# A change to a kernel

A Trainium2 kernel in Tile for eight cores. Each change is traced through the code before it is run; then its result is given, and at the end why.

## The inputs

From the reference program:

~~~python
kernel_name = 'mk_flamingo_gated_d2_seqx_r4_914268'
~~~

The reference program's inputs, by name, type and shape, before any split over the cores:

~~~text
x: bfloat16 [8, 512, 256]
ctx_1024: bfloat16 [8, 1601, 256]
g_xattn: bfloat16 [2]
g_ffn: bfloat16 [2]
L0_xattn_Wv: bfloat16 [256, 256]
L0_xattn_Wk: bfloat16 [256, 256]
L0_xattn_Wq: bfloat16 [256, 256]
L0_xattn_Wo: bfloat16 [256, 256]
L0_xattn_bo: bfloat16 [256]
L0_ffn_Wr: bfloat16 [256, 4]
L0_ffn_br: bfloat16 [4]
L0_ffn_We1: bfloat16 [4, 256, 1024]
L0_ffn_be1: bfloat16 [4, 1024]
L0_ffn_We2: bfloat16 [4, 1024, 256]
L0_ffn_be2: bfloat16 [4, 256]
L1_xattn_Q_weight: bfloat16 [256, 256]
L1_xattn_K_weight: bfloat16 [256, 256]
L1_xattn_V_weight: bfloat16 [256, 256]
L1_xattn_Q_A: bfloat16 [16, 256]
L1_xattn_Q_B: bfloat16 [256, 16]
L1_xattn_K_A: bfloat16 [16, 256]
L1_xattn_K_B: bfloat16 [256, 16]
L1_xattn_V_A: bfloat16 [16, 256]
L1_xattn_V_B: bfloat16 [256, 16]
L1_xattn_O_weight: bfloat16 [256, 256]
L1_ffn_gamma: bfloat16 [256]
L1_ffn_beta: bfloat16 [256]
L1_ffn_w_q: bfloat16 [2048, 256]
L1_ffn_keys: bfloat16 [8, 64, 2, 128]
L1_ffn_key_in: bfloat16 [4096, 256]
L1_ffn_key_out: bfloat16 [4096, 256]
~~~

## The kernel

This version passes the check below. Parts that the changes do not touch are left out, as marked.

~~~python
from contextlib import ExitStack
import ml_dtypes
import numpy as np
import concourse.bass as bass
import concourse.tile as tile
from concourse import mybir
from concourse.kernels.custom_comms.mesh import tile_mesh_allgather_device
F32 = mybir.dt.float32
BF = mybir.dt.bfloat16
I32 = mybir.dt.int32
ALU = mybir.AluOpType
ACTF = mybir.ActivationFunctionType
AX = mybir.AxisListType
P = 128
S = 512
D = 256
NK = 1601
KT = 13
KLAST = NK - 12 * P
H = 16
NB = 4
LN_EPS = 1e-5
GROUPS = [list(range(8))]
SAFE = 60.0
SLOT_NS = 1000
CH = [(0, 512), (512, 512), (1024, 512), (1536, NK - 1536)]
def input_shard_spec():
    ax = ("core_a", "core_b", "hbm")
    return {"x": (ax, None, None), "ctx_1024": (ax, None, None)}
def kernel(tc, ins, outs):
    nc = tc.nc
    V, A, G, T = nc.vector, nc.scalar, nc.gpsimd, nc.tensor
    out = outs[0]
    def kn(kt):
        return P if kt < 12 else KLAST
    def inline(arr, name):
        return nc.inline_tensor(arr, name=name)[:, :]
    with ExitStack() as top:
        const = top.enter_context(tc.sbuf_pool(name="const", bufs=1))
        small = top.enter_context(tc.sbuf_pool(name="small", bufs=4))
        def ctile(shape, dt, name, pool=const):
            return pool.tile(shape, dt, name=name, tag=name)
# ... lines 43 to 54 left out
        G.memset(neghalf[:], -0.5)
        zz = ctile([P, P], BF, "zz")
        G.memset(zz[:], 0.0)
        idx64 = ctile([P, 1, 64], I32, "idx64")
        iohi = ctile([P, P, 2], BF, "iohi")
        with ExitStack() as ph1:
            w1 = ph1.enter_context(tc.sbuf_pool(name="w1", bufs=1))
            st0 = ph1.enter_context(tc.sbuf_pool(name="st0", bufs=1))
            def load_w(key, eng, pool=w1):
                t = ctile([P, 2, D], BF, "raw_" + key, pool)
                eng.dma_start(out=t[:], in_=ins[key][:, :].rearrange("(c p) d -> p c d", p=P))
                return t
            ctx = ctile([P, KT, D], BF, "ctx", st0)
            wk = load_w("L0_xattn_Wk", nc.scalar, st0)
            for k0 in (0, 4, 8):
                nc.sync.dma_start(out=ctx[:, k0 : k0 + 4, :], in_=ins["ctx_1024"][0, k0 * P : (k0 + 4) * P, :].rearrange("(t p) d -> p t d", p=P))
            wq = load_w("L0_xattn_Wq", nc.scalar, st0)
            nc.sync.dma_start(out=ctx[0:KLAST, 12, :], in_=ins["ctx_1024"][0, 12 * P : NK, :])
# ... lines 73 to 102 left out
            nc.sync.dma_start(out=iota4[:], in_=inline(np.tile(np.arange(4, dtype=np.float32), (P, 1)), "c_iota4"))
# ... lines 104 to 146 left out
            def stats(src, mv):
                st = small.tile([P, 6], F32, name="ln_st", tag="ln_st")
                V.bn_stats(out=st[:], in_=src)
                V.bn_aggr(out=mv, in_=st[:])
            def rstd(mv, n):
                ve = small.tile([P, n], F32, name="ln_ve", tag=f"ln_ve{n}")
                V.tensor_scalar(out=ve[:].unsqueeze(2), in0=mv, scalar1=LN_EPS, scalar2=None, op0=ALU.add)
                rs = small.tile([P, n], F32, name="ln_rs", tag=f"ln_rs{n}")
                G.tensor_tensor(out=rs[:], in0=ve[:], in1=neghalf[:, 0:n], op=ALU.pow)
                return rs
            def layernorm(src, dst):
                mv = small.tile([P, 1, 2], F32, name="ln_mv", tag="ln_mv")
                stats(src, mv[:, 0, :])
                rs = rstd(mv[:, :, 1:2], 1)
                V.tensor_scalar(out=dst, in0=src, scalar1=mv[:, 0, 0:1], scalar2=rs[:], op0=ALU.subtract, op1=ALU.mult)
            def tview(tp):
                return tp.rearrange("p (dc oc) q -> p dc (oc q)", oc=2)
            big = ph1.enter_context(tc.sbuf_pool(name="big", bufs=2))
            ps_s = ph1.enter_context(tc.psum_pool(name="ps_s", bufs=2))
            ps_a = ph1.enter_context(tc.psum_pool(name="ps_a", bufs=1))
            ps_m = ph1.enter_context(tc.psum_pool(name="ps_m", bufs=3))
            order = ExitStack()
            order.enter_context(tc.manual_schedule(engines={mybir.EngineType.PE, mybir.EngineType.Activation}))
            def mm_ps():
                return ps_m.tile([P, 512], F32, name="mm", tag="mm")
            def tr_ps():
                return ps_m.tile([P, 8, P], BF, name="mmt", tag="mm")
            def sc_ps():
                return ps_s.tile([P, 2, 512], F32, name="sc", tag="sc")
            def acopy(out, in_):
                A.copy(out=out, in_=in_)
            def vcopy(out, in_):
                V.tensor_copy(out=out, in_=in_)
            def transpose_to(dst, src):
                tp = tr_ps()
                for c in range(2):
                    T.transpose(out=tp[:, c, :], in_=src[:, c * P : (c + 1) * P], identity=ident[:])
                V.tensor_copy(out=dst, in_=tp[:, 0:2, :])
            def wtrans(src):
                tp = tr_ps()
                for dc in range(2):
                    for oc in range(2):
                        T.transpose(out=tp[:, dc * 2 + oc, :], in_=src[:, oc, dc * P : (dc + 1) * P], identity=ident[:])
                return tp[:, 0:4, :]
            def padded(dst, tp, copy):
                for dc in range(2):
                    copy(out=dst[:, dc, :, 0:16], in_=tp[:, 2 * dc : 2 * dc + 2, :].rearrange("p o (h j) -> p (o h) j", j=16))
            xn4 = st0.tile([P, 4, D], BF, name="xn4")
            layernorm(x_sb[:, 0, :], xn4[:, 0, :])
            for k0 in range(0, KT, 4):
                G.memset(vv[:, k0 : min(k0 + 4, KT), :, 16:32], 0.0)
                G.memset(vv[:, k0 : min(k0 + 4, KT), :, 16:17], 1.0)
            G.iota(idx64[:], pattern=[[0, 1], [1, 64]], base=0, channel_multiplier=0)
            G.iota(iohi[:], pattern=[[1, P], [0, 2]], base=0, channel_multiplier=0, allow_small_or_imprecise_dtypes=True)
            def warm(n):
                wt = mm_ps()
                for _ in range(n):
                    T.matmul(out=wt[:], lhsT=zz[:], rhs=zz[:].unsqueeze(1).to_broadcast([P, 4, P]), start=True, stop=True)
            warm(13)
            def ctx_t(ci, copy):
                tp = tr_ps()
                for i, kt in enumerate(range(4 * ci, min(4 * ci + 4, KT))):
                    for c in range(2):
                        T.transpose(out=tp[:, c * 4 + i, 0 : kn(kt)], in_=ctx[0 : kn(kt), kt, c * P : (c + 1) * P], identity=ident[0 : kn(kt), 0 : kn(kt)])
                c0, n = CH[ci]
                copy(ctxT[:, :, c0 : c0 + n], tp.rearrange("p (c i) q -> p c (i q)", c=2)[:, :, 0:n])
            def k_mm(o, Gi, ci):
                c0, n = CH[ci]
                for c in range(2):
                    T.matmul(out=o, lhsT=wkT[:, c, 4 * Gi : 4 * Gi + 4, :].rearrange("p g j -> p (g j)"), rhs=ctxT[:, c, c0 : c0 + n], start=c == 0, stop=c == 1)
            def k_ev_v(out, in_):
                V.tensor_scalar(out=out, in0=in_, scalar1=aug[:], scalar2=None, op0=ALU.add)
            def k_ev_a(out, in_):
                A.activation(out=out, in_=in_, func=ACTF.Identity, bias=aug[:])
            qbd = {}
            def build_qbd(b):
                if b not in qbd:
                    qbd[b] = big.tile([P, 4, 256], BF, name="qbd", tag="qbd", bufs=2)
                for g in range(2):
                    V.tensor_scalar(out=qbd[b][:, :, g * P : (g + 1) * P], in0=qT[:, :, b * P : (b + 1) * P], scalar1=pmask[:, g : g + 1], scalar2=None, op0=ALU.mult)
# ... lines 227 to 236 left out
            for Gi in range(4):
                pk = mm_ps() if Gi < 2 else sc_ps()[:, 0, :]
                k_mm(pk[:, 0:512] if Gi < 2 else pk, Gi, 0)
                (k_ev_v if Gi % 2 else k_ev_a)(kT[:, Gi, 0:512], pk[:, 0:512] if Gi < 2 else pk)
            def q_rest(part):
                if part == 0:
                    mv3 = small.tile([P, 3, 2], F32, name="mv3", tag="mv3", bufs=1)
# ... lines 244 to 248 left out
                elif part == 1:
# ... lines 250 to 253 left out
                    vcopy(xnT[:].rearrange("p c (t q) -> p c t q", q=P)[:, :, 1:4, :], tq[:].rearrange("p (c t) q -> p c t q", c=2)[:, :, 1:4, :])
                else:
                    for Gi in (0, 1) if part == 2 else (2, 3):
                        pq = mm_ps()
                        for c in range(2):
# ... lines 259 to 262 left out
            flag = ctile([1, 1], I32, "flag", w1)
            def v_mm(k0):
                pv = mm_ps()
                k1 = min(k0 + 2, KT)
                for kt in range(k0, k1):
                    for c in range(2):
                        T.matmul(out=pv[0 : kn(kt), 256 * (kt - k0) : 256 * (kt - k0) + 256], lhsT=ctxT[:, c, kt * P : kt * P + kn(kt)], rhs=wvT[:, c, :], start=c == 0, stop=c == 1)
                n = kn(k1 - 1)
                A.copy(out=vv[0:n, k0:k1, :, 0:16], in_=pv[0:n, 0 : 256 * (k1 - k0)].rearrange("p (k h j) -> p k h j", h=H, j=16))
            def k_pair(ci, pr):
                for k in range(2):
                    pk = mm_ps()
                    k_mm(pk[:], 2 * pr + k, ci)
                    c0, n = CH[ci]
                    k_ev_v(kT[:, 2 * pr + k, c0 : c0 + n], pk[:])
            def k_last():
                pk = mm_ps()
                c0, n = CH[3]
                for Gi in range(4):
                    k_mm(pk[:, 128 * Gi : 128 * Gi + n], Gi, 3)
                k_ev_v(kT[:, :, c0 : c0 + n], pk.rearrange("p (g q) -> p g q", g=4)[:, :, 0:n])
            def k_absmax(ci):
                c0, n = CH[ci]
                V.tensor_reduce(out=kc[:, :, ci], in_=kT[:, :, c0 : c0 + n], axis=AX.X, op=ALU.max, apply_absolute_value=True)
            def guard_flag():
                V.tensor_reduce(out=kq[:, 0, :], in_=kc[:], axis=AX.X, op=ALU.max)
                pr4 = ctile([P, 4], F32, "pr4", w1)
                V.tensor_tensor(out=pr4[:], in0=kq[:, 0, :], in1=kq[:, 1, :], op=ALU.mult)
                pr16 = ctile([P, 4, 4], F32, "pr16", w1)
                V.tensor_tensor(out=pr16[:], in0=pr4[:].unsqueeze(2).to_broadcast([P, 4, 4]), in1=gmask[:].unsqueeze(1).to_broadcast([P, 4, 4]), op=ALU.mult)
                return pr16
            def guard_flag2(pr16):
                pg = mm_ps()
                T.matmul(out=pg[0:1, 0:16], lhsT=onesf[:], rhs=pr16[:].rearrange("p a b -> p (a b)"), start=True, stop=True)
                bmax = ctile([1, 1], F32, "bmax", w1)
                V.tensor_reduce(out=bmax[:], in_=pg[0:1, 0:16], axis=AX.X, op=ALU.max)
                V.tensor_scalar(out=flag[:], in0=bmax[:], scalar1=float(SAFE * 16.0), scalar2=None, op0=ALU.is_gt)
            def setup1():
# ... lines 301 to 331 left out
                v_mm(10)
                V.tensor_reduce(out=kq[:, 1, :], in_=qT[:], axis=AX.X, op=ALU.max, apply_absolute_value=True)
                pr16 = guard_flag()
                yield
# ... lines 336 to 339 left out
            def fallback(acc):
# ... lines 341 to 343 left out
                mx = small.tile([P, 256], F32, name="mx", tag="mx", bufs=1)
                mh = small.tile([P, 64], F32, name="mh", tag="mh", bufs=1)
                mz = st0.tile([P, 4, 4, 32], BF, name="mz", tag="mz", bufs=1)
                kg = big.tile([P, NK], BF, name="p1", tag="p1", bufs=1)
                qg = big.tile([P, P], BF, name="fq", tag="fq", bufs=1)
                V.memset(mz[:], 0.0)
                with tc.For_i(0, 4, 1) as Gi:
                    V.tensor_copy(out=kg[:], in_=kf[:, bass.ds(Gi * NK, NK)])
                    with tc.For_i(0, 4, 1) as t:
                        V.tensor_copy(out=qg[:], in_=qf[:, bass.ds(Gi * S + t * P, P)])
                        for g in range(4):
                            r = slice(32 * g, 32 * g + 17)
                            for ci, (c0, n) in enumerate(CH):
                                pm = mm_ps()
                                T.matmul(out=pm[:, 0:n], lhsT=qg[r, :], rhs=kg[r, c0 : c0 + n], start=True, stop=True, tile_position=(32 * g, 0))
                                V.tensor_reduce(out=mx[:, bass.ds(t * 64 + Gi * 16 + (g * 4 + ci), 1)], in_=pm[:, 0:n], axis=AX.X, op=ALU.max)
                V.tensor_reduce(out=mh[:], in_=mx[:].rearrange("p (h c) -> p h c", c=4), axis=AX.X, op=ALU.max, negate=True)
                for t in range(4):
                    V.tensor_copy(out=mz[:, :, :, 16], in_=mh[:, 16 * t : 16 * t + 16].rearrange("p (G g) -> p G g", g=4))
# ... lines 363 to 367 left out
                build_qbd(1)
                T.matmul(out=acc[:], lhsT=zz[:], rhs=zz[:].unsqueeze(1).to_broadcast([P, 4, P]), start=True, stop=False, skip_group_check=True)
                kg = big.tile([P, 4, P], BF, name="fk", tag="fk", bufs=1)
                vg = big.tile([P, H, 32], BF, name="fv", tag="fv", bufs=1)
                def tile_(kt, n, last):
# ... lines 373 to 376 left out
                    for u in range(2):
                        sc = sc_ps()
                        for j in range(2):
                            for k in range(2):
                                r = slice(64 * k, 64 * k + 64)
                                T.matmul(
                                    out=sc[0:n, k, 256 * j : 256 * j + 256], lhsT=kg[r, 2 * u + j, 0:n],
                                    rhs=qbd[0][r, 2 * u + j, :], start=True, stop=True, tile_position=(64 * k, 0),
                                )
                        pt = big.tile([P, 2, 2, 2, P], BF, name="pt", tag="pt", bufs=4)
                        A.activation(out=pt[0:n], in_=sc[0:n].rearrange("p k (j g q) -> p k j g q", g=2, q=P), func=ACTF.Exp, scale=1.0 / 16.0)
                        pts.append(pt)
                    for j in range(4):
                        for g in range(4):
                            T.matmul(
                                out=acc[32 * g : 32 * g + 32, j * P : (j + 1) * P],
                                lhsT=vg[0:n, 4 * j + g, :], rhs=pts[j // 2][0:n, g // 2, j % 2, g % 2, :],
                                start=False, stop=last, tile_position=(0, 32 * g), skip_group_check=True,
                            )
                with tc.For_i(0, 12, 1) as kt:
                    tile_(kt, P, False)
                tile_(12, KLAST, True)
            def setup2():
                tp = tr_ps()
# ... lines 401 to 425 left out
                for nm, raw in (("V", Vw), ("Q", Qw), ("K", Kw)):
# ... lines 427 to 429 left out
                    bT = w1.tile([16, 2, P], BF, name="bT" + nm)
# ... lines 431 to 434 left out
                    for c in range(2):
                        T.matmul(out=pe[:, c * D : (c + 1) * D], lhsT=bT[:, c, :], rhs=loraA[nm][:], start=True, stop=True)
                    V.tensor_tensor(out=e[:], in0=raw[:], in1=pe[:].rearrange("p (c d) -> p c d", c=2), op=ALU.add)
                    eff[nm] = e
# ... lines 439 to 446 left out
            def quad(t):
                sh = list(t.shape)
                if len(sh) == 4:
                    return t[:].rearrange("p c h j -> p (c h j)").rearrange("p (i d) -> p i d", d=D)
                return t[:].rearrange("p c s -> p (c s)").rearrange("p (i d) -> p i d", d=D)
            loads = []
            def prefetch3():
                spare = [big.tile([P, 4, D], BF, name=f"kin{i}", tag=f"kin{i}", bufs=1) for i in range(6)]
                bufs = [quad(wkT), quad(wqT), xn4[:], quad(xnT)] + [t[:] for t in spare]
                for i in range(12):
                    buf = bufs[i % len(bufs)]
                    if i < 8:
                        src = ins["L1_ffn_key_in"][:, :].rearrange("(p l) d -> p l d", l=32)[:, 4 * i : 4 * i + 4, :]
                    else:
                        src = ins["L1_ffn_w_q"][(i - 8) * 512 : (i - 7) * 512, :].rearrange("(b p) d -> p b d", p=P)
                    loads.append((buf, src))
                for buf, src in loads[: len(bufs)]:
                    nc.sync.dma_start(out=buf, in_=src)
# ... lines 465 to 468 left out
            def prefetch_out():
                src = ins["L1_ffn_key_out"][:, :].rearrange("(p l) d -> p l d", l=32)
                for i in range(4):
                    nc.sync.dma_start(out=ko[i // 2][:, 8 * (i % 2) : 8 * (i % 2) + 8, :], in_=src[:, 8 * i : 8 * i + 8, :])
            def setup3():
                n0 = 10
                for i in range(8):
                    tp = tr_ps()
                    kin = loads[i][0]
                    for c in range(2):
                        for k in range(4):
                            T.transpose(out=tp[:, c * 4 + k, :], in_=kin[:, k, c * P : (c + 1) * P], identity=ident[:])
                    (acopy if i % 2 else vcopy)(out=key_inT[:, :, 4 * i : 4 * i + 4, :], in_=tp.rearrange("p (c i) q -> p c i q", c=2))
                    if n0 + i < len(loads):
                        nc.sync.dma_start(out=loads[n0 + i][0], in_=loads[n0 + i][1])
# ... lines 484 to 491 left out
                for half in range(4):
                    wqp = loads[8 + half][0]
                    for dc in range(2):
                        pe = mm_ps()
                        for h in range(4):
                            T.matmul(out=pe[:, h * 64 : (h + 1) * 64], lhsT=wqp[:, h, dc * P : (dc + 1) * P], rhs=k4[:, 4 * (half % 2) + h, :, half // 2], start=True, stop=True)
                        A.copy(out=Wc[:, dc, half * 256 : (half + 1) * 256], in_=pe[:, 0:256])
                    yield 300
            M = {"pe": 0.0, "act": 0.0}
            ends = [0.0, 0.0]
            ready = {}
            lock = {"moe": False, "l1": False}
            def act_add(ns):
                M["act"] = max(M["act"], M["pe"]) + ns
                return M["act"]
            def rest(b, acc):
                oT = big.tile([P, 512], BF, name="oT", tag="oT")
# ... lines 509 to 514 left out
                rc = small.tile([P, H], F32, name="rc", tag="rc")
                V.reciprocal(out=rc[:], in_=t4[:, :, 16])
                at = big.tile([P, D], BF, name="at", tag="at")
                V.tensor_tensor(out=at[:].rearrange("p (h j) -> p h j", j=16), in0=t4[:, :, 0:16], in1=rc[:].unsqueeze(2).to_broadcast([P, H, 16]), op=ALU.mult)
                yield 260, 900
                aT = big.tile([P, 2, P], BF, name="aT", tag="aT")
                transpose_to(aT[:], at[:])
                yield 130, 450
                x1 = big.tile([P, D], F32, name="x1", tag="x1")
                x2 = big.tile([P, D], F32, name="x2", tag="x2")
                xT1 = big.tile([P, 2, P], BF, name="xT1", tag="xT1")
                xT2 = big.tile([P, 2, P], BF, name="xT2", tag="xT2")
# ... lines 527 to 530 left out
                xn = big.tile([P, D], BF, name="xn", tag="xn")
# ... lines 532 to 538 left out
                lg = small.tile([P, 8], F32, name="lg", tag="lg")
                G.memset(lg[:], -3.0e38)
                V.tensor_tensor(out=lg[:, 0:4], in0=pl[:, 0:4], in1=br[:], op=ALU.add)
                m8 = small.tile([P, 8], F32, name="m8", tag="m8")
                V.max(out=m8[:], in_=lg[:])
                i8 = small.tile([P, 8], mybir.dt.uint32, name="i8", tag="i8")
                V.max_index(out=i8[:], in_max=m8[:], in_values=lg[:])
                ixf = small.tile([P, 1], F32, name="ixf", tag="ixf")
                V.tensor_copy(out=ixf[:], in_=i8[:, 0:1])
                mk = big.tile([P, 4], F32, name="mk", tag="mk")
                V.tensor_scalar(out=mk[:], in0=iota4[:], scalar1=ixf[:], scalar2=th[:, 2:3], op0=ALU.is_equal, op1=ALU.mult)
                def up(e, hf, h1):
                    ph = mm_ps()
                    for f in range(4):
                        for c in range(2):
                            T.matmul(out=ph[:, f * P : (f + 1) * P], lhsT=We1[:, e, c, (hf * 4 + f) * P : (hf * 4 + f + 1) * P], rhs=xT1[:, c, :], start=c == 0, stop=c == 1)
                    k = e * 8 + hf * 4
                    V.tensor_tensor(
                        out=h1[:, hf * 4 : hf * 4 + 4, :], in0=ph[:].rearrange("p (f q) -> p f q", f=4),
                        in1=ncol[:, k : k + 4].unsqueeze(2).to_broadcast([P, 4, P]), op=ALU.max,
                    )
                def down(e, h1):
                    po = mm_ps()
                    for f in range(8):
                        T.matmul(out=po[:, 0:D], lhsT=h1[:, f, :], rhs=We2[:, e, f, :], start=f == 0, stop=False, skip_group_check=True)
                    for dc in range(2):
                        T.matmul(out=po[:, dc * P : (dc + 1) * P], lhsT=rsel[:, 2 * e + dc, :], rhs=cb[:], start=False, stop=True, skip_group_check=True)
                    V.scalar_tensor_tensor(out=x2[:], in0=po[:, 0:D], scalar=mk[:, e : e + 1], in1=(x1 if e == 0 else x2)[:], op0=ALU.mult, op1=ALU.add)
                while lock["moe"]:
                    yield 0, 300
                lock["moe"] = True
                prev = None
                for e in range(4):
                    h1 = big.tile([P, 8, P], BF, name="h1", tag="h1", bufs=3)
# ... lines 573 to 581 left out
                xn = big.tile([P, D], BF, name="xn", tag="xn")
# ... lines 583 to 587 left out
                tT = big.tile([P, 2, P], BF, name="tT", tag="tT")
# ... lines 589 to 593 left out
                yield 260, 600
                while lock["l1"]:
                    yield 0, 300
                lock["l1"] = True
                m4 = small.tile([P, 4], F32, name="m4", tag="m4")
                s1 = big.tile([P, NK], F32, name="s1", tag="s1", bufs=1)
                for ci, (c0, n) in enumerate(CH):
# ... lines 601 to 604 left out
                    if ci % 2:
                        yield 524, 0 if ci < 2 else 1700
                nm = small.tile([P, 1], F32, name="nm", tag="nm")
                V.tensor_reduce(out=nm[:], in_=m4[:], axis=AX.X, op=ALU.max, negate=True)
                yield 0, 300
                p1 = big.tile([P, NK], BF, name="p1", tag="p1", bufs=1)
                den = small.tile([P, 2], F32, name="den", tag="den")
                A.activation(out=p1[:, 0:1024], in_=s1[:, 0:1024], func=ACTF.Exp, bias=nm[:], accum_out=den[:, 0:1])
                e1 = act_add(1040)
                yield 0, 0 if final else 1000
                A.activation(out=p1[:, 1024:NK], in_=s1[:, 1024:NK], func=ACTF.Exp, bias=nm[:], accum_out=den[:, 1:2])
                rd = small.tile([P, 1], F32, name="rd", tag="rd")
# ... lines 617 to 621 left out
                p1T = big.tile([P, KT, P], BF, name="p1T", tag="p1T", bufs=1)
                for k0, k1 in ((0, 8), (8, 13)):
                    tp = tr_ps()
                    for kt in range(k0, k1):
                        T.transpose(out=tp[0 : kn(kt), kt - k0, :], in_=p1[:, kt * P : kt * P + kn(kt)], identity=ident[:])
                    if k1 == 8:
                        V.tensor_copy(out=p1T[:, 0:8, :], in_=tp[:])
                    else:
                        V.tensor_copy(out=p1T[:, 8:12, :], in_=tp[:, 0:4, :])
                        V.tensor_copy(out=p1T[0:KLAST, 12, :], in_=tp[0:KLAST, 4, :])
                    yield (530, max(0, e2 + 150 - M["pe"] - 530)) if k1 == 8 else (330, 600)
                pc = mm_ps()
                for dc in range(2):
                    for kt in range(KT):
                        T.matmul(out=pc[:, dc * P : (dc + 1) * P], lhsT=ctx[0 : kn(kt), kt, dc * P : (dc + 1) * P], rhs=p1T[0 : kn(kt), kt, :], start=kt == 0, stop=kt == KT - 1)
                pcT = big.tile([P, 2, P], BF, name="pcT", tag="pcT", bufs=1)
# ... lines 638 to 643 left out
                xn = big.tile([P, D], BF, name="xn", tag="xn")
                layernorm(x3[:, b, :], xn[:])
                lock["l1"] = False
                yield 260, 2500
                transpose_to(xT3[:, :, b * P : (b + 1) * P], xn[:])
# ... lines 649 to 652 left out
            def step(g):
                c = next(g, None)
                if c is None:
                    active.remove(g)
                    return 0
                cost, lat = c if isinstance(c, tuple) else (c, 400)
                M["pe"] += cost
                ready[g] = M["pe"] + lat
                return cost
            def pick(gens):
                for g in gens:
                    if ready.get(g, 0.0) <= M["pe"]:
                        return g
                return None
            def slot(budget=SLOT_NS):
                while budget > 0:
                    g = pick(active)
                    if g is None:
                        break
                    budget -= step(g)
            pend = []
            accs = {}
            def av(b, kt, pts):
                if kt == 0 and b not in accs:
                    accs[b] = ps_a.tile([P, 512], F32, name="acc", tag="acc")
# ... lines 678 to 680 left out
                for j in range(4):
                    for g in range(4):
                        T.matmul(
                            out=acc[32 * g : 32 * g + 32, j * P : (j + 1) * P],
                            lhsT=vv[0:n, kt, 4 * j + g, :], rhs=pts[j // 2][0:n, g // 2, j % 2, g % 2, :],
                            start=kt == 0 and j == 0, stop=kt == KT - 1, tile_position=(0, 32 * g), skip_group_check=True,
                        )
                if kt == KT - 1 and b > 0:
                    active.append(rest(b, acc))
                    step(active[-1])
            def scores(b, kt, u):
                n = kn(kt)
                M["pe"] = max(M["pe"], ends[-2] + 100) + 370
                ends.append(act_add(904))
                sc = sc_ps()
                for j in range(2):
                    for k in range(2):
                        r = slice(64 * k, 64 * k + 64)
                        T.matmul(
                            out=sc[0:n, k, 256 * j : 256 * j + 256], lhsT=kT[r, 2 * u + j, kt * P : kt * P + n],
                            rhs=qbd[b][r, 2 * u + j, :], start=True, stop=True, tile_position=(64 * k, 0),
                        )
                pt = big.tile([P, 2, 2, 2, P], BF, name="pt", tag="pt", bufs=4)
                A.activation(out=pt[0:n], in_=sc[0:n].rearrange("p k (j g q) -> p k j g q", g=2, q=P), func=ACTF.Exp, scale=1.0 / 16.0)
                return pt
            def hot(n):
                wt = sc_ps()
                for _ in range(n):
                    T.matmul(out=wt[:, 0, :], lhsT=zz[:], rhs=zz[:].unsqueeze(1).to_broadcast([P, 4, P]), start=True, stop=True)
            s1gen = setup1()
            dve = ExitStack()
            dve.enter_context(tc.manual_schedule(engines={mybir.EngineType.DVE}))
            fill = setup3()
            for b in range(NB):
                for kt in range(KT):
                    if b == 0 and kt == KT - 1:
                        for _ in s1gen:
                            pass
                        fv = nc.values_load(flag[0:1, 0:1], min_val=0, max_val=1)
                        tc.mark_branch_hint_location("fb", hint="LikelyTaken")
                        build_qbd(1)
                        dve.close()
                    elif kt == 6 and 1 <= b < NB - 1:
                        build_qbd(b + 1)
                    p0 = scores(b, kt, 0)
                    if b == 0:
                        next(s1gen, None)
                        if kt == 8:
                            active.append(setup2())
                        slot()
                    p1_ = scores(b, kt, 1)
                    if pend:
                        av(*pend.pop(0))
                    pend.append((b, kt, (p0, p1_)))
                    if b:
                        slot()
                if b == 0:
                    while pend:
                        av(*pend.pop(0))
                    with tc.If(fv != 0, label="fb"):
                        fallback(accs[0])
                    prefetch3()
                    active.append(rest(0, accs[0]))
                    step(active[-1])
            while pend:
                av(*pend.pop(0))
            prefetch_out()
            final.append(1)
            filling = True
            while active:
                g = pick(active)
                if g is not None:
                    step(g)
                    continue
                gap = min(ready[g] for g in active) - M["pe"]
                if filling and gap > 300:
                    c = next(fill, None)
                    filling = c is not None
                    M["pe"] += c or 0
                else:
                    if gap > 800:
                        hot(int(gap) // 400)
                    M["pe"] += gap
            order.close()
            for _ in fill:
                pass
        with ExitStack() as ph2:
            t1 = ph2.enter_context(tc.sbuf_pool(name="t1", bufs=1))
            tb = ph2.enter_context(tc.sbuf_pool(name="tb", bufs=2))
            ps_w = ph2.enter_context(tc.psum_pool(name="ps_w", bufs=3))
            ps_m = ph2.enter_context(tc.psum_pool(name="ps_m2", bufs=2))
            def two():
                return ps_w.tile([P, 2, 512], F32, name="two", tag="two")
            mine = t1.tile([P, 4], F32, name="mine")
            for c in range(2):
                V.bn_aggr(out=mine[:, 2 * c : 2 * c + 2], in_=bst[:, c].rearrange("p b s -> p (b s)"))
            sqm = t1.tile([P, 2], F32, name="sqm")
            mv2 = mine[:].rearrange("p (c s) -> p c s", s=2)
            V.tensor_tensor(out=sqm[:], in0=mv2[:, :, 0], in1=mv2[:, :, 0], op=ALU.mult)
            V.tensor_tensor(out=mv2[:, :, 1], in0=mv2[:, :, 1], in1=sqm[:], op=ALU.add)
            every = t1.tile([P, 8, 4], F32, name="every")
            tile_mesh_allgather_device(tc, every[:], mine[:], "R p f -> S p R f", replica_groups=GROUPS)
            tot = t1.tile([P, 2, 2], F32, name="tot")
            V.tensor_reduce(out=tot[:].rearrange("p c s -> p (c s)"), in_=every[:].rearrange("p r f -> p f r"), axis=AX.X, op=ALU.add)
            V.tensor_scalar(out=tot[:], in0=tot[:], scalar1=0.125, scalar2=None, op0=ALU.mult)
            var = t1.tile([P, 2], F32, name="var")
            V.tensor_tensor(out=var[:], in0=tot[:, :, 0], in1=tot[:, :, 0], op=ALU.mult)
            V.tensor_tensor(out=var[:], in0=tot[:, :, 1], in1=var[:], op=ALU.subtract)
            V.tensor_scalar(out=var[:], in0=var[:], scalar1=0.0, scalar2=1e-5, op0=ALU.max, op1=ALU.add)
            rst = t1.tile([P, 2], F32, name="rst")
            G.tensor_tensor(out=rst[:], in0=var[:], in1=neghalf[:, 0:2], op=ALU.pow)
            sc_a = t1.tile([P, 2], F32, name="sc_a")
            sc_b = t1.tile([P, 2], F32, name="sc_b")
            V.tensor_tensor(out=sc_a[:], in0=rst[:], in1=cols[:, 32:34], op=ALU.mult)
            V.tensor_tensor(out=sc_b[:], in0=tot[:, :, 0], in1=sc_a[:], op=ALU.mult)
            V.tensor_tensor(out=sc_b[:], in0=cols[:, 34:36], in1=sc_b[:], op=ALU.subtract)
            xbn = t1.tile([P, 2, S], BF, name="xbn")
            for c in range(2):
                V.tensor_scalar(out=xbn[:, c, :], in0=xT3[:, c, :], scalar1=sc_a[:, c : c + 1], scalar2=sc_b[:, c : c + 1], op0=ALU.mult, op1=ALU.add)
            ph2.enter_context(tc.manual_schedule(engines={mybir.EngineType.PE, mybir.EngineType.Activation, mybir.EngineType.DVE}))
            gl = t1.tile([P, 32, S], BF, name="gl")
            def gelu(i0, i1):
                for i in range(i0, i1):
                    po = two()
                    for k in range(2):
                        for c in range(2):
                            T.matmul(out=po[:, k, :], lhsT=key_inT[:, c, 2 * i + k, :], rhs=xT3[:, c, :], start=c == 0, stop=c == 1)
                    A.activation(out=gl[:, 2 * i : 2 * i + 2, :], in_=po[:], func=ACTF.Gelu)
            st = [dict() for _ in range(4)]
            def sims(t):
                sp = two()
                for n in range(2):
                    for c in range(2):
                        T.matmul(out=sp[:, n, :], lhsT=xbn[:, c, t * P : (t + 1) * P], rhs=Wc[:, c, n * 512 : (n + 1) * 512], start=c == 0, stop=c == 1)
                st[t]["sp"] = sp
            def top_a(t):
                sp = st[t]["sp"]
                emb = tb.tile([P, 16, 64], I32, name="emb", tag="emb", bufs=1)
                V.scalar_tensor_tensor(out=emb[:], in0=sp[:].bitcast(I32).rearrange("p a (b c) -> p (a b) c", c=64), scalar=-64, in1=idx64[:].to_broadcast([P, 16, 64]), op0=ALU.bitwise_and, op1=ALU.bitwise_or)
                tops = tb.tile([P, 16, 8], F32, name="tops", tag="tops")
                for i in range(16):
                    V.max(out=tops[:, i, :], in_=emb[:, i, :].bitcast(F32))
                ti = tb.tile([P, 2, 8, 8], I32, name="ti", tag="ti")
                tf = tops[:].rearrange("p (s h) a -> p s h a", s=2)
                tI = tops[:].bitcast(I32).rearrange("p (s h) a -> p s h a", s=2)
                V.tensor_scalar(out=ti[:, 0], in0=tI[:, 0], scalar1=63, scalar2=6, op0=ALU.bitwise_and, op1=ALU.logical_shift_left)
                V.tensor_scalar(out=ti[:, 1], in0=tI[:, 1], scalar1=63, scalar2=None, op0=ALU.bitwise_and)
                cs = tb.tile([P, 8, 28], F32, name="cs", tag="cs")
                ci = tb.tile([P, 8, 28], I32, name="ci", tag="ci")
                for (src, dst, op) in ((tf, cs, ALU.add), (ti, ci, ALU.bitwise_or)):
                    V.tensor_tensor(
                        out=dst[:, :, 0:16].rearrange("p h (a b) -> p h a b", b=8),
                        in0=src[:, 0, :, 0:2].unsqueeze(3).to_broadcast([P, 8, 2, 8]),
                        in1=src[:, 1].unsqueeze(2).to_broadcast([P, 8, 2, 8]), op=op,
                    )
                    V.tensor_tensor(
                        out=dst[:, :, 16:28].rearrange("p h (a b) -> p h a b", b=2),
                        in0=src[:, 0, :, 2:8].unsqueeze(3).to_broadcast([P, 8, 6, 2]),
                        in1=src[:, 1, :, 0:2].unsqueeze(2).to_broadcast([P, 8, 6, 2]), op=op,
                    )
                ce = tb.tile([P, 8, 28], I32, name="ce", tag="ce")
                V.scalar_tensor_tensor(out=ce[:].rearrange("p h a -> p (h a)"), in0=cs[:].bitcast(I32).rearrange("p h a -> p (h a)"), scalar=-4096, in1=ci[:].rearrange("p h a -> p (h a)"), op0=ALU.bitwise_and, op1=ALU.bitwise_or)
                t2 = tb.tile([P, 8, 8], F32, name="t2", tag="t2")
                for h in range(8):
                    V.max(out=t2[:, h, :], in_=ce[:, h, :].bitcast(F32))
                dd = tb.tile([P, 8, 8], F32, name="dd", tag="dd")
                V.tensor_tensor(out=dd[:], in0=t2[:], in1=t2[:, :, 0:1].to_broadcast([P, 8, 8]), op=ALU.subtract)
                ei = tb.tile([P, 2, 64], I32, name="ei", tag="ei")
                t2i = t2[:].bitcast(I32).rearrange("p h r -> p (h r)")
                V.tensor_scalar(out=ei[:, 0, :], in0=t2i, scalar1=5, scalar2=127, op0=ALU.logical_shift_right, op1=ALU.bitwise_and)
                V.tensor_scalar(out=ei[:, 1, :], in0=t2i, scalar1=31, scalar2=None, op0=ALU.bitwise_and)
                eb = tb.tile([P, 3, 64], BF, name="eb", tag="eb")
                V.tensor_copy(out=eb[:, 0:2, :], in_=ei[:])
                st[t].update(dd=dd, eb=eb)
            def exps(t):
                A.activation(out=st[t]["dd"][:], in_=st[t]["dd"][:], func=ACTF.Exp)
            def top_b(t):
                dd, eb = st[t]["dd"], st[t]["eb"]
                sm = tb.tile([P, 8], F32, name="sm", tag="sm")
                V.tensor_reduce(out=sm[:], in_=dd[:], axis=AX.X, op=ALU.add)
                V.reciprocal(out=sm[:], in_=sm[:])
                V.tensor_tensor(out=eb[:, 2, :].rearrange("p (h r) -> p h r", r=8), in0=dd[:], in1=sm[:].unsqueeze(2).to_broadcast([P, 8, 8]), op=ALU.mult)
            def top_c(t):
                tr(t, 2, 3)
                oj, w2 = st[t]["oj"], st[t]["eT"][:, 2, :].rearrange("p (g t) -> p g t", t=2)
                (V if t == 3 else G).tensor_tensor(out=oj[:], in0=oj[:], in1=w2.unsqueeze(2).to_broadcast([P, 32, 32, 2]), op=ALU.mult)
            def tr(t, j0, j1):
                if "eT" not in st[t]:
                    st[t]["eT"] = tb.tile([P, 3, 64], BF, name="eT", tag="eT")
                tp = ps_m.tile([P, 8, P], BF, name="mm2t", tag="mm2")
                for half in range(2):
                    r = slice(64 * half, 64 * half + 64)
                    for j in range(j0, j1):
                        T.transpose(out=tp[r, j, 0:64], in_=st[t]["eb"][r, j, :], identity=ident[r, r])
                V.tensor_copy(out=st[t]["eT"][:, j0:j1, :], in_=tp[:, j0:j1, 0:64])
            def onehot_j(t):
                oj = tb.tile([P, 32, 32, 2], BF, name="oj", tag="oj")
                lo2 = st[t]["eT"][:, 1, :].rearrange("p (g t) -> p g t", t=2)
                V.tensor_tensor(out=oj[:], in0=iohi[:, 0:32, :].unsqueeze(1).to_broadcast([P, 32, 32, 2]), in1=lo2.unsqueeze(2).to_broadcast([P, 32, 32, 2]), op=ALU.is_equal)
                st[t].update(oj=oj, cc=tb.tile([P, 32, P], BF, name="cc", tag="cc"), ws=[])
            def onehot_i(t, c0=0, c1=4):
                if c0 == 0:
                    st[t]["oi"] = tb.tile([P, 32, P, 2], BF, name="oi", tag="oi")
                oi = st[t]["oi"]
                hi2 = st[t]["eT"][:, 0, :].rearrange("p (g t) -> p g t", t=2)
                for g0 in range(8 * c0, 8 * c1, 8):
                    gs = slice(g0, g0 + 8)
                    V.tensor_tensor(out=oi[:, gs], in0=iohi[:].unsqueeze(1).to_broadcast([P, 8, P, 2]), in1=hi2[:, gs].unsqueeze(2).to_broadcast([P, 8, P, 2]), op=ALU.is_equal)
            def weights(t, keep=0):
                oi, oj = st[t]["oi"], st[t]["oj"]
                if keep:
                    st[t]["py"] = ps_m.tile([P, 512], F32, name="mm2", tag="mm2")
                for k in range(4):
                    wp = two()
                    for i in range(16):
                        tg, t2_ = (k * 16 + i) // 2, i % 2
                        for half in range(2):
                            r = slice(64 * half, 64 * half + 64)
                            T.matmul(out=wp[:, half, i * 32 : (i + 1) * 32], lhsT=oi[r, tg, :, t2_], rhs=oj[r, tg, :, t2_], start=True, stop=True, tile_position=(64 * half, 0))
                    for _ in range(keep + 3 if keep and k == 3 else keep):
                        T.matmul(out=st[t]["py"][:], lhsT=zz[:], rhs=zz[:].unsqueeze(1).to_broadcast([P, 4, P]), start=True, stop=True)
                    ws = tb.tile([P, 2, 32, 16], BF, name="ws", tag="ws", bufs=8)
                    A.copy(out=ws[:], in_=wp[:].rearrange("p s (t l) -> p s l t", l=32))
                    st[t]["ws"].append(ws)
            def mults(t):
                for k in range(4):
                    (G if k < (3, 3, 2, 0)[t] else V).tensor_tensor(
                        out=st[t]["cc"][:].rearrange("p l (s t) -> p s l t", s=2)[:, :, :, k * 16 : (k + 1) * 16],
                        in0=st[t]["ws"][k][:],
                        in1=gl[:, :, t * P : (t + 1) * P].rearrange("p l (s t) -> p s l t", s=2)[:, :, :, k * 16 : (k + 1) * 16],
                        op=ALU.mult,
                    )
            def project(t):
                py = st[t].get("py") or ps_m.tile([P, 512], F32, name="mm2", tag="mm2")
                for lo in range(32):
                    T.matmul(out=py[:, 0:D], lhsT=st[t]["cc"][:, lo, :], rhs=ko[lo // 16][:, lo % 16, :], start=lo == 0, stop=lo == 31)
                st[t]["py"] = py
            def store(t):
                outt = tb.tile([P, D], BF, name="outt", tag="outt")
                V.scalar_tensor_tensor(out=outt[:], in0=st[t]["py"][:, 0:D], scalar=th[:, 3:4], in1=x3[:, t, :], op0=ALU.mult, op1=ALU.add)
                allo = tb.tile([P, 8, D], BF, name="allo", tag="allo")
                tile_mesh_allgather_device(tc, allo[:], outt[:], "R p f -> S p R f", replica_groups=GROUPS)
                nc.sync.dma_start(out=out[:, t * P : (t + 1) * P, :].rearrange("r p d -> p r d"), in_=allo[:])
            gelu(0, 3)
            sims(0)
            sims(1)
            top_a(0)
            gelu(3, 9)
            tr(0, 0, 2)
            gelu(9, 16)
            top_a(1)
            onehot_j(0)
            onehot_i(0)
            tr(1, 0, 2)
            exps(0)
            exps(1)
            top_b(0)
            top_c(0)
            onehot_j(1)
            top_b(1)
            top_c(1)
            sims(2)
            weights(0)
            onehot_i(1)
            top_a(2)
            exps(2)
            tr(2, 0, 2)
            mults(0)
            weights(1)
            onehot_j(2)
            onehot_i(2)
            top_b(2)
            top_c(2)
            sims(3)
            project(0)
            top_a(3)
            exps(3)
            mults(1)
            tr(3, 0, 2)
            weights(2)
            project(1)
            store(0)
            onehot_j(3)
            top_b(3)
            onehot_i(3, 0, 2)
            top_c(3)
            onehot_i(3, 2, 4)
            mults(2)
            store(1)
            weights(3, keep=1)
            project(2)
            mults(3)
            project(3)
            store(2)
            store(3)
~~~

## The check

Each version is built for the chip and then run in the instruction-level simulator with its race detector on. The run must end, and the outputs must be finite and agree with the reference within bounds. A version can fail by a data race, a semaphore race, a deadlock, NaN or inf, wrong values, a read of memory that it has not written, or a refusal by the build. The simulator fills memory that was never written with NaN and refuses most reads of bytes that still belong to an earlier tile. Tile gives a tile its slot at its first write; tiles of one tag take their slots in the order in which the code first writes them, while other ready work may be reordered; a deadlock over slots is found when the kernel is built. The race detector takes semaphore waits and drains, with what follows from them, as order. Queue order serves between TensorE's matmuls and transposes, except in the row-tile case below; on another engine it does not order a compute instruction's write after an earlier compute instruction's read, whatever the distance. It also counts as data races, when nothing orders them, two engines on one PSUM bank and 32-partition quadrant, reads included; two matmuls from different row tiles of one tiling mode into one bank and quadrant; and two Pool instructions in which different Q7 cores both read or both write the same 16 partitions, the cores being counted from each operand's start partition. A wait on an engine's compute instruction covers its earlier compute instructions. Most reads of SBUF or PSUM bytes last written under another tensor's name are refused, padding included.

## Change 1, to the kernel above

~~~diff
--- before.py
+++ after.py
@@ -886,19 +886,15 @@
                 for g0 in range(8 * c0, 8 * c1, 8):
                     gs = slice(g0, g0 + 8)
                     V.tensor_tensor(out=oi[:, gs], in0=iohi[:].unsqueeze(1).to_broadcast([P, 8, P, 2]), in1=hi2[:, gs].unsqueeze(2).to_broadcast([P, 8, P, 2]), op=ALU.is_equal)
-            def weights(t, keep=0):
+            def weights(t, k0=0, k1=4):
                 oi, oj = st[t]["oi"], st[t]["oj"]
-                if keep:
-                    st[t]["py"] = ps_m.tile([P, 512], F32, name="mm2", tag="mm2")
-                for k in range(4):
+                for k in range(k0, k1):
                     wp = two()
                     for i in range(16):
                         tg, t2_ = (k * 16 + i) // 2, i % 2
                         for half in range(2):
                             r = slice(64 * half, 64 * half + 64)
                             T.matmul(out=wp[:, half, i * 32 : (i + 1) * 32], lhsT=oi[r, tg, :, t2_], rhs=oj[r, tg, :, t2_], start=True, stop=True, tile_position=(64 * half, 0))
-                    for _ in range(keep + 3 if keep and k == 3 else keep):
-                        T.matmul(out=st[t]["py"][:], lhsT=zz[:], rhs=zz[:].unsqueeze(1).to_broadcast([P, 4, P]), start=True, stop=True)
                     ws = tb.tile([P, 2, 32, 16], BF, name="ws", tag="ws", bufs=8)
                     A.copy(out=ws[:], in_=wp[:].rearrange("p s (t l) -> p s l t", l=32))
                     st[t]["ws"].append(ws)
@@ -910,9 +906,9 @@
                         in1=gl[:, :, t * P : (t + 1) * P].rearrange("p l (s t) -> p s l t", s=2)[:, :, :, k * 16 : (k + 1) * 16],
                         op=ALU.mult,
                     )
-            def project(t):
+            def project(t, l0=0, l1=32):
                 py = st[t].get("py") or ps_m.tile([P, 512], F32, name="mm2", tag="mm2")
-                for lo in range(32):
+                for lo in range(l0, l1):
                     T.matmul(out=py[:, 0:D], lhsT=st[t]["cc"][:, lo, :], rhs=ko[lo // 16][:, lo % 16, :], start=lo == 0, stop=lo == 31)
                 st[t]["py"] = py
             def store(t):
@@ -926,9 +922,9 @@
             sims(1)
             top_a(0)
             gelu(3, 9)
+            top_a(1)
             tr(0, 0, 2)
             gelu(9, 16)
-            top_a(1)
             onehot_j(0)
             onehot_i(0)
             tr(1, 0, 2)
@@ -946,30 +942,34 @@
             exps(2)
             tr(2, 0, 2)
             mults(0)
+            sims(3)
             weights(1)
             onehot_j(2)
             onehot_i(2)
             top_b(2)
+            project(0)
             top_c(2)
-            sims(3)
-            project(0)
+            mults(1)
+            project(1)
             top_a(3)
+            weights(2)
             exps(3)
-            mults(1)
             tr(3, 0, 2)
-            weights(2)
-            project(1)
             store(0)
+            store(1)
             onehot_j(3)
+            onehot_i(3, 0, 2)
             top_b(3)
-            onehot_i(3, 0, 2)
             top_c(3)
+            mults(2)
+            weights(3, 0, 2)
             onehot_i(3, 2, 4)
-            mults(2)
-            store(1)
-            weights(3, keep=1)
-            project(2)
+            project(2, 0, 8)
+            weights(3, 2, 3)
+            project(2, 8, 16)
+            weights(3, 3, 4)
+            project(2, 16, 32)
+            store(2)
             mults(3)
             project(3)
-            store(2)
             store(3)
~~~

### Trace

1. The diff, hunk by hunk.
 - `weights(t, keep=0)` becomes `weights(t, k0=0, k1=4)`. The early allocation of `st[t]["py"]` (pool `ps_m2`, tag `mm2`) and the `zz` filler matmuls into it are removed.
 - `project(t)` gains `l0, l1`; the loop over `lo` can be cut. PSUM tag `mm2`, buffers `cc` and `ko`.
 - `top_a(1)` moves ahead of `tr(0, 0, 2)` and `gelu(9, 16)`; tags `emb`, `dd`, `eb`, `two`.
 - `sims(3)` moves ahead of `weights(1)`; tag `two`.
 - `project(0)` moves ahead of `top_c(2)`; `mults(1)` and `project(1)` move ahead of `top_a(3)`; `weights(2)` moves ahead of `exps(3)`; `tr(3, 0, 2)` now follows both projections. `store(1)` joins `store(0)`.
 - The tail cuts `weights(3)` in three and `project(2)` in three, interleaved; `store(2)` moves ahead of `mults(3)`.

2. The split of `weights`. Tile k uses `tg = (k*16+i)//2`: k=0 reads groups 0..7, k=1 reads 8..15, k=2 reads 16..23, k=3 reads 24..31. `onehot_i(3, 0, 2)` writes `range(0, 16, 8)`, groups 0..15, before `weights(3, 0, 2)`. `onehot_i(3, 2, 4)` writes 16..31 before `weights(3, 2, 3)`. Each `ws` is appended in order 0, 1, 2, 3, so `st[t]["ws"][k]` in `mults(3)` names the right tile. All bytes are written before use.

3. The split of `project(2)`. Calls cover lo 0..7, 8..15, 16..31. The first call finds no `py` and allocates; it stores `st[2]["py"]`, so the later calls take the same tile. `start` is true only at lo=0 and `stop` only at lo=31. Could the matmuls of `weights(3)` between the parts clear the open group's bits? The Trainium skill's PSUM page says a `first_mm` clears its own 2 KiB bank only; `wp` comes from tag `two`, in other banks. The sum survives. `st[3]` has no early `py` any more, so `project(3)` allocates its own, with `start` at lo=0.

4. Row tiles in `weights`: half 0 and half 1 write `wp[:, 0]` and `wp[:, 1]`, each 512 fp32, one whole bank. Different row tiles stay in different banks. That is settled by the `out=wp[:, half, ...]` index.

5. `top_a(1)` early. DVE order: `top_a(0)`, `top_a(1)`, `tr(0)` copy. `emb` has one slot, freed by the `V.max` loop of `top_a(0)`. `dd` and `eb` have two slots, for t=0 and 1. `sp1` is freed earlier than before. `tr(0)` reads `eb` of t=0, still held. No cycle.

6. Tag `two`, three slots. `sims(2)` holds one until `top_a(2)`, and `weights(0)` rotates in the other two, its copies being on ACT. `sims(3)` is then written after `top_a(2)` in code order, needs nothing later, and holds one until `top_a(3)`; `weights(1)` rotates in two. `weights(2)` comes after `top_a(3)`. Enough.

7. SBUF tags. `ws` has 8: `weights(2)` needs those of t=0, read by `mults(0)`; `weights(3)` needs those of t=1, read by `mults(1)`. `oi` for t=2 needs `weights(0)`, for t=3 needs `weights(1)`. `cc` of t=2 is first written in `mults(2)`, after `project(0)`; that of t=3 in `mults(3)`, after `project(1)`. `eT` of t=3 needs `onehot_i(1)` and `top_c(1)`. Every release stands earlier in the code.

8. Tag `mm2`, `bufs=2`. Its users in order of first write after `top_c(1)` are:
 - `tr(2, 0, 2)`: slot released by its `V.tensor_copy`.
 - `project(0)`: py0, say slot A. Its last reader is the `V.scalar_tensor_tensor` in `store(0)`.
 - `top_c(2)` through `tr(2, 2, 3)`: slot B, released by its DVE copy.
 - `project(1)`: py1, slot B. Its last reader is in `store(1)`.
 - `tr(3, 0, 2)`: a third `tp`, while A and B are both live.
 So the transposes of `tr(3, 0, 2)` can start only when `store(0)` or `store(1)` has read its `py`.

9. Can `store(0)` run ahead of `tr(3, 0, 2)`? Before this part comes `tc.manual_schedule(engines={PE, Activation, DVE})`, so DVE keeps the order of the code. On DVE that order is `top_a(3)`, the `V.tensor_copy(out=st[t]["eT"][:, j0:j1, :], in_=tp...)` of `tr(3, 0, 2)`, then `store(0)`'s `scalar_tensor_tensor`. The copy reads `tp`, which the transposes write; the transposes wait for a slot; the slot waits for `store(0)`; `store(0)` is queued behind the copy. The cycle is closed.

10. Could `project(1)` take its slot after `tr(3, 0, 2)` and so break the cycle? Slots of one tag go in code order, and PE is also manual: the matmuls of `project(1)` stand ahead of the transposes. The slot of py1 is taken first on every schedule. Might py0 be released without `store(0)`? `st[0]["py"]` is read at `in0=st[t]["py"][:, 0:D]`, so no.

11. Comparison with the old order as a count check: py0, `tr(3, 0, 2)`, then `project(1)`, `store(0)`. The transposes took the slot beside py0 and released it by the copy before py1 was needed. Only two were live at a time. The new order needs three.

12. The remaining places. Past the block, `top_c(3)` would come after both stores with both slots free, then py2 and py3 would take two, with `store(2)` ahead of `project(3)`. `outt` and `allo` have two slots; `store(2)` would reuse those of `store(0)`, whose reads need no later DVE work. No second fault appears there.

13. Weighing. The splits and other moves stay clean. The slot cycle between `tr(3, 0, 2)` and `store(0)` on tag `mm2` does not depend on timing and should be met when the build allocates slots, before any simulated run. The forecast is a deadlock found by the build.

Verdict before the run: it deadlocks (chance of passing: 3 in 100).

### Result

The version deadlocked.

~~~text
concourse.bass_interp.DeadlockException: Deadlock detected!
Tile mm2t_4717 (needed by I-4718, InstMatmult from kernel.py::874) is waiting for a slot of tag 'mm2' of pool 'ps_m2' (bufs=2); all of that tag's slots are held by mm2_4454, mm2_4496.
If the tiles on a line above must be live at the same time, raise bufs= for their tag or give some of them another tag.
Core 0, ins I-4719, InstMatmult from kernel.py::874 deadlocked waiting for instruction I-4718, InstMatmult from kernel.py::874 to start in instruction I-4719
Core 0, ins I-4720, InstMatmult from kernel.py::874 deadlocked waiting for instruction I-4719, InstMatmult from kernel.py::874 to start in instruction I-4720
Core 0, ins I-4722, InstTensorCopy from kernel.py::875 deadlocked waiting for instruction I-4719, InstMatmult from kernel.py::874 to complete in instruction I-4722
Core 0, ins I-4722, InstTensorCopy from kernel.py::875 deadlocked waiting for instruction I-4721, InstMatmult from kernel.py::874 to complete in instruction I-4722
Core 0, ins I-4722, InstTensorCopy from kernel.py::875 deadlocked waiting for instruction I-4720, InstMatmult 
~~~

## Trying a fix

Steps 8 and 9 found it: mm2t_4717, needed by I-4718, is the tile of tr(3, 0, 2); holders mm2_4454 and mm2_4496 are py0 and py1; I-4722 is the DVE copy blocking store(0). With both projections early, the DVE read of py0 or of py1 must precede that copy; moving store(0) does that for py0.

~~~diff
--- before.py
+++ after.py
@@ -955,6 +955,6 @@
             weights(2)
             exps(3)
+            store(0)
             tr(3, 0, 2)
-            store(0)
             store(1)
             onehot_j(3)
~~~

On DVE the read of py0 now stands after top_a(3) and ahead of the transposes' copy, and project(0) needs neither, so one mm2 slot comes free while py1 keeps the other. top_c(3) follows store(1) and finds both free. No space is added. The remaining risk is a fault hidden behind the deadlock, in the interleaved tail or the collectives inside the stores; the recount of tags two, ws, cc and eT shows none. Chance of passing: 88 in 100.

The patched version passed the check.

The run confirms that `store(0)` ahead of `tr(3, 0, 2)` opens the cycle; it did not run on a chip, and no hunk was tested alone. The patch cures the fault. It gives up queueing the `eT` copy before the `py0` read, so those transposes wait for that read. Moving `project(1)` back behind `tr(3, 0, 2)` is another place to mend, at the price of that part of the move; it was not run. Moving `tr(3, 0, 2)` alone ahead of `project(1)` would not do, because it reads the `eb` that `top_a(3)` makes.

## Why change 1 failed

A slot of `mm2` passes on only after the last use of its tile, and under `tc.manual_schedule` DVE keeps code order, so the release that a new tile waits for may not be queued behind an instruction that itself waits for that tile, as the copy does through the transposes. Both rules come from the code and Tile's slot rule. Before the change, `tr(3, 0, 2)` stood ahead of `project(1)`, which kept two tiles live at most.

On a chip. The build stops while the instructions are being ordered, so no program exists and nothing reaches a chip.

The trace in hindsight. The forecast of the trace was right. Steps 8 and 9 decided it: step 8 counted "a third `tp`, while A and B are both live", and step 9 closed the loop through the in-order DVE queue. Step 10 rightly ruled out an escape by another slot order, and the comparison with the old order in step 11 holds.

The printed part of the message does not reach `store(0)`; its place in the cycle comes from the code and from the pass of the patched version. That version keeps the split `weights`, the split `project(2)` and the early `sims(3)`, so its pass settles the doubts of steps 2 to 7 and 12 under this check, for the hunks taken together. The steps that decide the case rest on printed lines.

To carry over. When calls that take slots of a small tag are reordered on manually scheduled engines, list the tag's first writes in code order, and count the live tiles at each. Where all slots are taken, check that at least one is released by an instruction that does not wait for the new tile, directly or through queue order. The other releases may stand behind it, as that of `store(1)` does in the patched version.
